# A change to a kernel

A Trainium2 kernel in raw Bass. Each change is traced through the code before it is run; then its result is given, and at the end why.

## The inputs

The reference program's inputs, by name, type and shape:

~~~text
L0_attn_x: float32 [8, 512, 128]
L0_attn_Wq: float32 [128, 128]
L0_attn_bq: float32 [128]
L0_attn_Wk: float32 [128, 128]
L0_attn_bk: float32 [128]
L0_attn_Wv: float32 [128, 128]
L0_attn_bv: float32 [128]
L0_attn_Wo: float32 [128, 128]
L0_attn_bo: float32 [128]
L0_ffn_W1: float32 [8, 128, 512]
L0_ffn_b1: float32 [8, 512]
L0_ffn_W2: float32 [8, 512, 128]
L0_ffn_b2: float32 [8, 128]
L0_ffn_Wr: float32 [128, 8]
L0_ffn_br: float32 [8]
L1_attn_Wq: float32 [128, 128]
L1_attn_Wk: float32 [128, 128]
L1_attn_Wv: float32 [128, 128]
L1_attn_Wo: float32 [128, 128]
L1_ffn_router_w: float32 [16, 128]
L1_ffn_router_b: float32 [16]
L1_ffn_w1: float32 [16, 128, 512]
L1_ffn_b1: float32 [16, 512]
L1_ffn_w2: float32 [16, 512, 128]
L1_ffn_b2: float32 [16, 128]
~~~

## The kernel

This version passes the check below. Parts that the changes do not touch are left out, as marked.

~~~python
from contextlib import ExitStack
import concourse.bass as bass
import numpy as np
from concourse import mybir
ALU = mybir.AluOpType
ACT = mybir.ActivationFunctionType
F32 = mybir.dt.float32
BF16 = mybir.dt.bfloat16
I32 = mybir.dt.int32
U32 = mybir.dt.uint32
AX_X = mybir.AxisListType.X
P = 128
D = 128
BATCHES, SEQ = 8, 512
TOKENS = BATCHES * SEQ
NT = TOKENS // P
GT = SEQ // P
NG = NT // GT
HEADS = 16
HD = D // HEADS
# ... lines 21 to 26 left out
MOE = [dict(E=E0, S=S0, tiles=TOKENS * 2 // (S0 * P) + E0 - 1), dict(E=E1, S=S1, tiles=E1)]
assert CAPACITY == S1 * P
SLOTS = max(m["tiles"] * m["S"] * P for m in MOE)
# ... lines 30 to 35 left out
FULL = tuple(-(-(2 * n * SEQ - E0 * (S0 * P - 1)) // (S0 * P)) for n in EARLY_BATCHES)
REST = tuple(MOE[0]["tiles"] - n for n in FULL)
FIRST_DONE = FULL[0] + 2 * E0 - 4
FILLS = 8
# ... lines 40 to 45 left out
SUBLAYERS = [FFN0, ATTN, FFN0, FFN1, LINATTN, FFN1]
PARTS = 3
PRODUCTS = PARTS * PARTS
QK_ROWS = PRODUCTS * HD
STACK = 96
M_ROW = QK_ROWS
HALF = 64
GROUPS = NG * 4
QK_RING = 4
HI_RING = 3
AHEAD = 2
V_RING = 3
EARLY = 8
# ... lines 59 to 64 left out
def constant_layout():
    at, out = 0, {}
    for name, n in [("ident", P), ("before", P), ("ones", P), ("tokid", NT), ("eoff", E1),
                    ("region", E1), ("tile", MOE[0]["tiles"]),
                    ("of_expert", E0), ("tile_at", 2), ("looked_up", 2),
                    ("trash", SLOTS // P), ("blockmask", D), ("headmask", HEADS),
                    ("rope_c", SEQ), ("rope_s", SEQ)]:
# ... lines 72 to 74 left out
def constants():
# ... lines 76 to 87 left out
    put("tile", np.arange(MOE[0]["tiles"]))
# ... lines 89 to 93 left out
    put("headmask", (p[:, None] // HD) == np.arange(HEADS)[None, :])
    inv = (1.0 / 10000.0 ** (np.arange(0, HD, 2) / HD)).astype(np.float32)
    ang = (np.arange(SEQ, dtype=np.float32)[:, None] * inv[None, :]).astype(np.float32).astype(np.float64)
    dim = p // HEADS
# ... lines 98 to 111 left out
def build(nc, x_in, cst_in, w_in, ex0_in, ex1_in, out):
# ... lines 113 to 116 left out
    with ctx:
# ... lines 118 to 130 left out
        XT = sb("XT", [P, 2, SEQ])
# ... lines 132 to 142 left out
        arena = sb("arena", [P, ARENA])
# ... lines 144 to 164 left out
        PL = cv([2, GT, E1])
# ... lines 166 to 171 left out
        ET = cv([MOE[0]["tiles"]], I32)
        MARK = cv([2], BF16)
        PICK = cv([max(REST) + max(REST) % 2], BF16)
        TS = cv([MOE[0]["tiles"]], I32)
# ... lines 176 to 193 left out
        QS = cv([QK_RING, 4, SEQ], BF16)
        KS = cv([QK_RING, 4, SEQ], BF16)
        QH = cv([HI_RING, 2, SEQ], BF16)
        KH = cv([HI_RING, 2, SEQ], BF16)
        PT = cv([2, 4, GT, SEQ])
        VA = cv([V_RING * GT, HEADS, HD + 1])
# ... lines 200 to 203 left out
        OT = cv([SEQ])
        RD = cv([GT, 4])
        AO = cv([GT, D])
        AT = cv([SEQ])
        QF = cv([2, SEQ])
        QT = cv([2, SEQ])
        QR = cv([2, SEQ])
        QP = cv([PARTS, 2, SEQ], BF16)
        cv = Carver()
        cv.at = behind
        LQM = cv([2, SEQ])
        LQE = cv([2, SEQ])
        LQF = cv([2, SEQ])
# ... lines 217 to 220 left out
        BD = cv([2, D + HEADS])
        LRD = cv([2, GT, HEADS])
        LDN = cv([2, GT, HEADS])
        LAO = cv([2, GT, D])
        LAT = cv([2, SEQ])
# ... lines 226 to 229 left out
        BUFS = [nc.dram_tensor("dispatched0", (E0 * REGION + SPARE, ROW), F32).ap(),
                nc.dram_tensor("dispatched1", (E1 * REGION, ROW), F32).ap()]
        YK = nc.dram_tensor("expert_out", (PAIRS + SLOTS, D), F32).ap()
        QKD = nc.dram_tensor("qk_products", (BATCHES, 2, PRODUCTS, P, SEQ), BF16).ap()
# ... lines 234 to 253 left out
        s_y, s_yc = sem("y_done"), sem("y_copied")
# ... lines 255 to 261 left out
        s_qd = sem("qk_parts_stored")
# ... lines 263 to 270 left out
        s_rot0, s_hi0, s_r10 = sem("first_half_roped"), sem("first_hi_half"), sem("first_rest1_half")
        s_mid0, s_lo0 = sem("first_mid_half"), sem("first_lo_half")
        s_va, s_fill = sem("v_copied"), sem("stack_filled")
        s_st = [sem(f"stack_in{r}") for r in range(QK_RING)]
        s_hi_in = [sem(f"upper_stack_in{r}") for r in range(HI_RING)]
        s_nmi = [sem(f"max_rows_in{r}") for r in range(QK_RING)]
        s_e, s_exp = sem("scores_done"), sem("exp_done")
        s_m, s_mr = sem("max_scores_done"), sem("max_done")
# ... lines 279 to 292 left out
        s_lmin, s_pl = sem("negative_part_ready"), sem("ranks_read")
        block = ctx.enter_context(nc.Block())
        def ffn_of(L):
            return sum(k in (FFN0, FFN1) for k in SUBLAYERS[:L])
        FFNS = [k for k in SUBLAYERS if k in (FFN0, FFN1)]
        def moe_of(f):
            return MOE[0 if FFNS[f] == FFN0 else 1]
        def first_kind(f):
            return sum(k == FFN0 for k in FFNS[:f])
        TILES0 = [sum(moe_of(j)["tiles"] for j in range(f)) for f in range(len(FFNS) + 1)]
        def rounds(f, r):
            return len(range(r, moe_of(f)["tiles"], RING))
        def rounds0(f, r):
            return sum(rounds(j, r) for j in range(f))
        def out_ring(S):
            return OUT_RING if S == S0 else RING
# ... lines 309 to 314 stand in the diff
            n = chunks_held(S)
            at = 2048 // n * (q % n)
            return PS[:, at:at + S * P]
        def fused(L):
            return L == 0 or SUBLAYERS[L - 1] in (FFN0, FFN1) and SUBLAYERS[L] in FUSED
        def under_attention(L):
            return L > 0 and SUBLAYERS[L - 1] == ATTN
        def hidden_route(L):
            return L > 0 and SUBLAYERS[L - 1] in (ATTN, LINATTN)
        def rows0(L):
            return NG * sum(k in (ATTN, LINATTN) for k in SUBLAYERS[:L])
        def routed_before(L):
            return NG * sum(k in (FFN0, FFN1) and not hidden_route(j) for j, k in enumerate(SUBLAYERS[:L]))
        def dispatched(L):
            return 16 * 2 * NT * sum(k in (FFN0, FFN1) and not under_attention(j)
                                     for j, k in enumerate(SUBLAYERS[:L + 1])) - 16 * 2 * GT * EARLY_BATCHES[0]
# ... lines 331 to 345 left out
        def _(sp):
# ... lines 347 to 360 left out
            def fetch(L, i, u):
                f = ffn_of(L)
                src = YK[0:PAIRS, :].rearrange("(k t p) c -> p k t c", k=2, p=P)
                if not (isinstance(i, int) and i == 0):
                    sp.wait_ge(s_comb, i * 2 + (f * NG + u - 1))
                for k in range(2):
                    sp.dma_start(YC[:, u, k], src[:, k, bass.ds(i * (2 * GT) + u * GT, GT), :])\
                      .then_inc(s_yin[u], 16)
            def fetches(L):
                for i in range(1, NG // 2):
                    fetch(L, i, 0)
                    fetch(L, i, 1)
            def store_queries(b, n):
                sp.dma_start(QKD[b, 0, PARTS * n:PARTS * n + PARTS].rearrange("a r t -> r a t"),
                             QP[:, :, 0, :]).then_inc(s_qd, 16)
# ... lines 376 to 381 stand in the diff
                    store_queries(0, n)
                sp.wait_ge(s_lo0, 2)
                for n in range(PARTS):
                    store_keys(0, n)
            def moe(L):
                if L and fused(L):
                    fetches(L - 1)
                f = ffn_of(L)
                m, T0 = moe_of(f), TILES0[ffn_of(L)]
                S, tiles, ex = m["S"], m["tiles"], ex_in[SUBLAYERS[L] == FFN1]
                buf = BUFS[0 if S == S0 else 1]
                def where(tau):
                    if S == S0:
                        row = sp.value_load(TS[0:1, bass.ds(tau, 1)], min_val=0, max_val=E0 * REGION + SPARE - S0 * P)
                        e = sp.value_load(ET[0:1, bass.ds(tau, 1)], min_val=0, max_val=E0 - 1)
# ... lines 397 to 423 left out
                def load(i, c):
                    tau, r = i * RING + c, c % RING
                    if S == S0 and tau == full - E0 // 2:
                        sp.wait_ge(s_tiles, first_kind(f) + 1)
                    if S == S0 and full - E0 // 2 <= tau < full:
                        for e in range(2):
                            clear_tail(2 * (tau - (full - E0 // 2)) + e)
                    if S == S0 and tau == full:
                        sp.wait_ge(s_tails, 16 * E0 * (first_kind(f) + 1))
                    if f == 0 and tau == full:
                        sp.wait_ge(s_spare, 16 * (SPARE // (S0 * P)))
                        sp.wait_ge(s_disp, dispatched(L))
                    if under_attention(L) and tau == full:
                        for u in range(2):
                            sp.wait_ge(s_batch[u], 16 * 2 * GT * (NG // 2))
                    row, e = where(tau)
                    sp.wait_ge(s_yc, T0 + tau - (RING - 1))
                    rows_in(r, row)
                    expert_in(r, e)
                    if L == 0 and tau == FIRST_DONE + RING:
                        for k in range(OUT_RING):
                            sp.wait_ge(s_yo[k], 16 * S * len(range(k, FIRST_DONE, OUT_RING)))
                        fetch(L, 0, 0)
                for r in range(RING):
                    row, e = where(r)
                    rows_in(r, row)
                    if S == S0:
                        expert_in(r, e)
                whole = tiles // RING - 1
                for i in range(0, whole):
                    for c in range(RING):
                        load(i, RING + c)
                for c in range(RING * (whole + 1), tiles):
# ... lines 457 to 462 stand in the diff
                    if L > 0:
                        fetch(L, 0, 0)
                    fetch(L, 0, 1)
            def linear(L):
                fetches(L - 1)
            def attention(L):
                def store(b):
                    sp.wait_ge(s_lo, b)
# ... lines 471 to 489 stand in the diff
                    for k in range(2):
                        sp.dma_start(QS[M_ROW + k:M_ROW + k + 1, r].rearrange("o h (a t) -> o (h a) t", t=P),
                                     NMT[16 * k:16 * k + 16, :]).then_inc(s_nmi[r], 16)
                def clear(e):
                    sp.dma_start(BUFS[1][e * REGION:e * REGION + CAPACITY, :].rearrange("(p r) c -> p r c", p=P),
                                 ZERO[:, 0:1, :].to_broadcast((P, S1, ROW))).then_inc(s_cleared, 16)
# ... lines 496 to 505 stand in the diff
                        fetch(L - 1, (b + 2) // 2, b % 2)
                    if 0 <= G - FIRST_CLEAR < E1:
                        clear(G - FIRST_CLEAR)
                    if g == 0 and b >= 0 and batch(b + 1):
                        store(b + 1)
            for L, kind in enumerate(SUBLAYERS):
                if kind in (FFN0, FFN1):
                    moe(L)
                elif kind == ATTN:
                    attention(L)
                else:
                    linear(L)
            L = len(SUBLAYERS) - 1
            res = out.rearrange("(t p) d -> p t d", p=P)
            src = YK[0:PAIRS, :].rearrange("(k t p) c -> p k t c", k=2, p=P)
            for c in range(NG // 2):
                cols = slice(c * 2 * GT, (c + 1) * 2 * GT)
                sp.dma_start(YF[:, 0, cols], src[:, 0, cols, :]).then_inc(s_yl[c], 16)
            for b in range(NG):
                cols = slice(b * GT, b * GT + GT)
# ... lines 526 to 529 left out
        def _(pool):
            nc.gpsimd.memset(ZERO[:, :, :], 0.0).then_inc(s_zero, 1)
            chain = Chain(pool, s_pool_chain)
            def moe(L):
                f = ffn_of(L)
                m, T0 = moe_of(f), TILES0[ffn_of(L)]
                S, tiles = m["S"], m["tiles"]
# ... lines 537 to 550 left out
                def fill(n):
# ... lines 552 to 555 left out
                    if n < QK_RING:
                        pool.memset(QS[64:STACK, n], 0.0).then_inc(s_fill, 1)
                    else:
                        pool.memset(KS[64:STACK, n - QK_RING], 1.0).then_inc(s_fill, 1)
                def fills_done(tau):
                    return min(max(0, (tau - FIRST_FILL + 1) // 2), FILLS)
                def scatter(i, c):
                    tau = i * RING + c
                    r = tau % out_ring(S)
                    pool.wait_ge(s_yc, T0 + tau + 1)
# ... lines 566 to 569 left out
                    if L == 0 and tau == FIRST_DONE + 2:
                        pool.wait_ge(s_st1, 1)
                        pool.wait_ge(s_fill, fills_done(tau))
                        chain(pool.memset(LN[:, 7, :], -0.5))
                        deviation(slice(0, GT)).then_inc(s_rs1, 1)
# ... lines 575 to 577 left out
                whole = tiles // RING
# ... lines 579 to 581 left out
                for c in range(RING * whole, tiles):
# ... lines 583 to 612 left out
            def attention(L):
                def deviations(b):
                    cols = slice(b * GT, b * GT + GT)
                    pool.wait_ge(s_st1, b + 1)
                    deviation(cols).then_inc(s_rs1, 1)
                def rotate(b):
# ... lines 619 to 621 left out
                    pool.tensor_tensor(QR[:, :, :], QF[:, :, :], QP[:, 0], ALU.subtract).then_inc(s_r1, 1)
                    pool.wait_ge(s_mid, b)
                    pool.tensor_tensor(QP[:, 2], QR[:, :, :], QP[:, 1], ALU.subtract).then_inc(s_lo, 1)
                pool.wait_ge(s_fill, FILLS)
                pool.wait_ge(s_st1, 1)
                chain(pool.memset(SUM[:, 0], 0.0))
                for b in range(-EARLY // 4, NG):
# ... lines 629 to 663 left out
            def route_tags(L, r):
                f, u, cols = ffn_of(L), r % 2, slice(r * GT, r * GT + GT)
# ... lines 666 to 670 left out
            def route_rows(L, r):
                f, u, t0 = ffn_of(L), r % 2, r * GT
                cols = slice(t0, t0 + GT)
# ... lines 674 to 686 left out
            def route_slots(L, r):
                f, u, E = ffn_of(L), r % 2, E0
                cols = slice(r * GT, r * GT + GT)
# ... lines 690 to 729 left out
        def _(act):
            def route(L):
                f, z = ffn_of(L), routed_before(L)
                def root(b):
                    cols = slice(b * GT, b * GT + GT)
# ... lines 735 to 748 left out
                def rows(b):
# ... lines 750 to 752 left out
                    act.activation(XT[:, b % 2, :], bank(b % 2), ACT.Copy).then_inc(s_fc, 1)
                def second_rows(b):
                    act.wait_ge(s_fx, z + b + 1)
                    act.activation(XR[:, 1, b * GT:b * GT + GT, 0:D], XR[:, 0, b * GT:b * GT + GT, 0:D], ACT.Copy)\
# ... lines 757 to 766 left out
            def moe(L):
                f = ffn_of(L)
                m, T0 = moe_of(f), TILES0[ffn_of(L)]
                S, tiles = m["S"], m["tiles"]
                func = ACT.Gelu_apprx_tanh if SUBLAYERS[L] == FFN0 else ACT.Gelu
                if not hidden_route(L):
                    route(L)
                act.wait_ge(s_gap, f + 1)
                act.activation(R1[:, 5, :], R1[:, 4, :], ACT.Exp).then_inc(s_ex, 1)
                def gelus(i, c):
                    tau, r = i * RING + c, c % RING
                    for q in range(FC):
                        act.wait_ge(s_h, tau * FC + (T0 * FC + q + 1))
                        if q == 0 and not (isinstance(i, int) and i == 0 and c < PAIR):
                            act.wait_ge(s_y, T0 + tau - (PAIR - 1))
                        act.activation(HT[:, c % PAIR, q, 0:S * P], hidden_chunk(S, q),
# ... lines 783 to 790 stand in the diff
                for i in range(0, whole):
                    for c in range(RING):
                        gelus(i, RING + c)
                for c in range(RING * (whole + 1), tiles):
                    gelus(0, c)
            def front_rows(L, b):
                act.wait_ge(s_tr, rows0(L) + b + 1)
                act.activation(XT[:, 0, :], bank(7), ACT.Copy).then_inc(s_xt, 1)
            def first_high():
# ... lines 800 to 810 stand in the diff
                    act.activation(QP[:, 0], QF[:, :, :], ACT.Copy).then_inc(s_hi, 1)
                def middle_part(b):
                    act.wait_ge(s_r1, b)
                    act.activation(QP[:, 1], QR[:, :, :], ACT.Copy).then_inc(s_mid, 1)
                def batch_rows(r, n=7):
                    act.wait_ge(s_tr2, r + 1)
                    act.activation(XT[:, 1, :], bank(n), ACT.Copy).then_inc(s_xt2, 1)
                def ranks(r, n=7):
                    act.wait_ge(s_rank, NG * ffn_of(L + 1) + r + 1)
                    act.activation(RKB[:, r % 2, :], bank(n, 0, GT * E0), ACT.Copy).then_inc(s_rk, 1)
                def last_deviation():
                    cols = slice((NG - 1) * GT, NG * GT)
                    act.wait_ge(s_v7, 1)
                    act.activation(LN[:, 8, cols], LN[:, 6, cols], ACT.Sqrt).then_inc(s_d7, 1)
                def last_rows():
                    rows = XRB[:, (NG - 1) % 2]
                    act.wait_ge(s_xs2, NG)
                    act.activation(rows[:, 1, :, 0:D], rows[:, 0, :, 0:D], ACT.Copy).then_inc(s_row, 1)
                def exp(G, j, k):
                    act.wait_ge(s_e, 16 * G + 4 * j + k + 1)
# ... lines 831 to 834 left out
                def values(G):
# ... lines 836 to 838 left out
                    act.activation(OT[:, :], bank(6), ACT.Copy).then_inc(s_ot, 1)
                def negmax(G):
                    act.wait_ge(s_nmp, G + 1)
                    if G > 0:
                        act.wait_ge(s_nmi[(G - 1) % QK_RING], 32 * ((G - 1) // QK_RING + 1))
                    act.activation(NMT[0:32, :], bank(7, 0, P)[0:32, :], ACT.Copy).then_inc(s_nmt, 1)
                def out_rows(b):
                    act.wait_ge(s_ap, b + 1)
                    act.activation(AT[:, :], bank(7), ACT.Copy).then_inc(s_at, 1)
                def step(G, j):
                    b, g = G // 4, G % 4
                    has_e = 0 <= G < GROUPS
                    if has_e:
# ... lines 852 to 854 left out
                    if j == 1 and 0 <= G + 1 < GROUPS:
                        negmax(G + 1)
                    if has_e:
# ... lines 858 to 860 left out
                    if j == 1 and G == GROUPS:
                        batch_rows(NG - 2, 0)
                    if j == 0 and G == GROUPS + 1:
                        ranks(NG - 2, 2)
                    if j == 2 and G == GROUPS + 2:
                        last_deviation()
                    if j == 3 and g == 2 and batch(b + 2):
                        front_rows(L, b + 2)
                    if has_e:
                        exp(G, j, 2)
                        exp(G, j, 3)
                    if j == 3 and 0 <= G - 1 < GROUPS:
                        values(G - 1)
                    if j == 2 and g == 1 and batch(b - 2) and b - 2 != NG - 2:
                        batch_rows(b - 2)
                        if b - 2 == NG - 1:
                            last_rows()
                    if j == 0 and g == 0 and batch(b + 1) and b + 1 > 0:
# ... lines 879 to 885 stand in the diff
            def linear(L):
                f = ffn_of(L + 1)
                def centre(rows, b, s, s_mid):
                    act.wait_ge(s, b + 1)
                    for j in range(GT):
                        t = b * GT + j
                        ins = act.activation(rows[:, j, 0:D], X[:, t, :], ACT.Identity, bias=LN[:, 8, t:t + 1])
                    ins.then_inc(s_mid, 1)
                def scale(rows, b, s_mid, s_in, s_out):
                    act.wait_ge(s_mid, b + 1)
                    act.wait_ge(s_in, b + 1)
                    for j in range(GT):
                        t = b * GT + j
                        ins = act.activation(rows[:, j, 0:D], rows[:, j, 0:D], ACT.Identity, scale=RSTD[:, t:t + 1])
                    ins.then_inc(s_out, 1)
# ... lines 901 to 906 left out
                def front_rows(b):
# ... lines 908 to 910 left out
                    act.activation(XT[:, 0, :], bank(0), ACT.Copy).then_inc(s_l1c, 1)
                def features(b):
# ... lines 913 to 921 left out
                    act.activation(LV[:, u, :, 0:D], kv[:, :, D:2 * D], ACT.Copy).then_inc(s_lv, 1)
# ... lines 923 to 926 left out
                def out_rows(b):
                    act.wait_ge(s_la, b + 1)
                    act.activation(LAT[:, b % 2], bank(7), ACT.Copy).then_inc(s_lat, 1)
# ... lines 930 to 933 left out
                def batch_rows(r):
# ... lines 935 to 937 left out
                    act.activation(XT[:, 1, :], bank(0), ACT.Copy).then_inc(s_l2c, 1)
                def second_rows(r):
                    act.wait_ge(s_l2x, r + 1)
                    act.activation(XR[:, 1, r * GT:r * GT + GT, 0:D], XR[:, 0, r * GT:r * GT + GT, 0:D], ACT.Copy)\
# ... lines 942 to 957 left out
            def second_experts(L):
# ... lines 959 to 962 left out
                for c in range(NG // 2):
                    cols = slice(c * 2 * GT, (c + 1) * 2 * GT)
# ... lines 965 to 979 left out
        def _(pe):
# ... lines 981 to 984 left out
            def tile_lookup(q, n, tiles):
                pe.wait_ge(s_tab, 2 * q + 2)
                pe.matmul(bank(n, 32, 32 + tiles), LOOK[:, 0, :], PICK[:, 0:tiles], start=True, stop=True)
                pe.matmul(bank(n, 96, 96 + tiles), LOOK[:, 1, :], PICK[:, 0:tiles], start=True, stop=True)\
# ... lines 989 to 1055 left out
            def moe(L):
                f = ffn_of(L)
                m, T0 = moe_of(f), TILES0[ffn_of(L)]
                E, S, tiles = m["E"], m["S"], m["tiles"]
# ... lines 1060 to 1072 left out
                def turn(i, c):
                    tau, r = i * RING + c, c % RING
                    pe.wait_ge(s_xp[r], i * 16 + 16 * (rounds0(f, r) + c // RING + 1))
                    if not (isinstance(i, int) and i == 0 and c == 0):
                        pe.wait_ge(s_xpc, T0 + tau)
# ... lines 1078 to 1080 left out
                def hidden(i, c):
                    tau, r = i * RING + c, c % RING
                    pe.wait_ge(s_we[r], i * 16 + 16 * (rounds0(f, r) + c // RING + 1))
                    pe.wait_ge(s_xpc, T0 + tau + 1)
                    for q in range(FC):
                        if not (isinstance(i, int) and i == 0 and c == 0 and q < chunks_held(S)):
                            pe.wait_ge(s_g, tau * FC + (T0 * FC + q + 1 - chunks_held(S)))
# ... lines 1088 to 1092 left out
                    if L == 0 and tau == FIRST_DONE + 6:
                        turn_first()
                    if L == 0 and tau == FIRST_DONE + 7:
                        project_first(0)
                    if L == 0 and tau == FIRST_DONE + 8:
                        project_first(1)
                def outputs(i, c):
                    tau, r = i * RING + c, c % RING
                    pe.wait_ge(s_g, tau * FC + (T0 * FC + FC))
                    if not (isinstance(i, int) and i == 0 and c == 0):
                        pe.wait_ge(s_yc, T0 + tau)
# ... lines 1104 to 1117 left out
                whole = (tiles - 2) // RING
# ... lines 1119 to 1126 left out
                for c in range(RING * whole + 1, tiles + 1):
                    if c + 1 < tiles:
                        turn(0, c + 1)
                    if c < tiles:
                        hidden(0, c)
                    outputs(0, c - 1)
            def attention(L):
# ... lines 1134 to 1148 left out
                def scores(G, j, k):
                    if G > 0 or j > 0 or k >= 2:
                        pe.wait_ge(s_exp, 16 * G + 4 * j + k - 1)
                    pe.matmul(bank(4 + k % 2), KS[0:STACK, G % QK_RING, j, P * k:P * k + P], QS[0:STACK, G % QK_RING, j, :],
                              start=True, stop=True).then_inc(s_e, 1)
                def maxima(G, j, w):
                    n = 2 * j + w
                    head, a, r, z = n // GT, n % GT, G % QK_RING, G % HI_RING
                    if 8 * G + n < 2:
                        pe.wait_ge(s_rope, 4)
                    if 8 * G + n >= 2:
                        pe.wait_ge(s_mr, 8 * G + n - 1)
                    pe.matmul(bank(2 * w), QS[0:HALF, r, head, P * a:P * a + P], KS[0:HALF, r, head, :],
                              start=True, stop=True)
                    pe.matmul(bank(2 * w + 1), QH[HALF:P, z, head, P * a:P * a + P], KH[HALF:P, z, head, :],
                              start=True, stop=True).then_inc(s_m, 1)
# ... lines 1165 to 1178 left out
                def negmax(G):
                    pe.wait_ge(s_nmf, G + 1)
                    pe.transpose(bank(7, 0, P)[0:32, :], NMF.rearrange("p a b -> p (a b)"), ident)\
                        .then_inc(s_nmp, 1)
# ... lines 1183 to 1205 left out
                    pe.wait_ge(s_xt2, r + 1)
                    for a in range(GT):
                        mm = pe.matmul(bank(n, E0 * a, E0 * a + E0), XT[:, 1, P * a:P * a + P], wt("r0"),
                                       start=True, stop=True)
                    mm.then_inc(s_lg, 1)
                def route_ranks(r, n=7):
                    pe.wait_ge(s_mask, NG * fr + r + 1)
                    m_ = MB[:, r % 2].rearrange("p a b -> p (a b)")[:, 0:GT * E0]
                    pe.matmul(bank(n, 0, GT * E0), before_bf[:, :], m_, start=True, stop=False)
                    for a in range(GT - 1):
                        pe.matmul(bank(n, E0 * (a + 1), E0 * GT).rearrange("p (a b) -> p a b", b=E0), ones_bf[:, :],
                                  m_[:, E0 * a:E0 * a + E0].unsqueeze(1).to_broadcast((P, GT - 1 - a, E0)),
                                  start=False, stop=False)
                    pe.matmul(bank(n, 0, GT * E0).rearrange("p (a b) -> p a b", b=E0), ones_bf[:, :],
                              SUM[:, r % 2, 0:E0].unsqueeze(1).to_broadcast((P, GT, E0)), start=False, stop=True)\
# ... lines 1221 to 1227 stand in the diff
                        scores(G, j, 0)
                        scores(G, j, 1)
                    if j == 0 and G == GROUPS:
                        pe.wait_ge(s_mr, 8 * GROUPS)
                        turn_rows(NG - 2, 0)
                    if j == 2 and G == GROUPS:
                        route_logits(NG - 2, 1)
                    if has_w:
                        weigh(G - 1, j)
                    if j == 0 and G == GROUPS + 1:
                        route_ranks(NG - 2, 2)
                    if j == 1 and G == GROUPS + 1:
                        pe.wait_ge(s_sum0, 2)
                        pe.matmul(bank(3, 0, E0), ones_bf[:, :], SUM[:, EARLY_BATCHES[1] % 2, 0:E0], start=True, stop=True)\
                          .then_inc(s_counts0, 1)
                    if j == 2 and G == GROUPS + 1:
                        tile_places(2, 3)
                    if j == 3 and G == GROUPS + 1:
                        tile_lookup(2, 3, FULL[1])
                    if has_e:
# ... lines 1248 to 1256 left out
                    if j == 0 and g == 2 and batch(b - 2) and b - 2 != NG - 2:
                        pe.wait_ge(*read)
                        route_logits(b - 2)
                        read = (s_lgc, NG * fr + b - 1)
                    if j == 1 and g == 2 and batch(b - 1):
                        pe.wait_ge(*read)
                        project(b - 1)
                        read = (s_od, b)
                    if j == 2 and g == 2 and batch(b + 2):
                        pe.wait_ge(*read)
                        turn_front(b + 2)
                        read = (s_xt, rows0(L) + b + 3)
                    if j > 0 and g == 3 and batch(b + 2):
                        pe.wait_ge(*read)
                        project_front(b + 2, j)
                        read = (s_rope, 4 * (b + 2) + j + 1)
# ... lines 1273 to 1279 stand in the diff
                        maxima(H, j, 0)
                        maxima(H, j, 1)
                    if j == 0 and 0 <= G + 1 < GROUPS:
                        pe.wait_ge(*read)
                        negmax(G + 1)
                        read = (s_nmt, G + 2)
                    if j == 1 and 0 <= G - 2 < GROUPS:
                        pe.wait_ge(*read)
                        turn_values(G - 2)
                        read = (s_td, G - 1)
                    if j == 3 and g == 1 and batch(b - 1):
                        pe.wait_ge(*read)
                        turn_out(b - 1)
                        read = (s_at, b)
                    if j == 3 and g == 2 and batch(b + 2):
# ... lines 1295 to 1302 left out
                for G in range(4 - EARLY, GROUPS + LATE):
                    for j in range(4):
                        read = step(G, j, read)
            def linear(L):
# ... lines 1307 to 1335 left out
                def numerators(b):
# ... lines 1337 to 1340 left out
                    for j in range(GT):
                        mm = pe.matmul(PS[:, 2560 + 256 * j:2560 + 256 * j + D + HEADS],
# ... lines 1343 to 1413 left out
        def _(dve):
# ... lines 1415 to 1440 left out
            def tile_marks(n, upper):
                chain(dve.tensor_tensor(RE[:, 3, :], bank(n, 0, E0), cst("of_expert"), ALU.mult))
                chain(dve.tensor_reduce(RE[:, 4, 0:1], RE[:, 3, :], AX_X, ALU.add))
                chain(dve.tensor_tensor(RE[:, 5, 0:1], RE[:, 4, 0:1], cst("tile_at")[:, upper:upper + 1], ALU.is_gt))
            def tile_picks(n, q, tiles):
                dve.tensor_scalar(PICK[:, 0:tiles], cst("tile")[:, 0:tiles], bank(n, 16, 17), RE[:, 5, 0:1],
# ... lines 1447 to 1453 left out
            def full_tiles(n, bk):
# ... lines 1455 to 1462 left out
                tile_rows(bk, q, slice(0, full), s_tiles0)
            def route(L):
# ... lines 1465 to 1506 left out
                def choose(b):
                    u, n, cols = b % 2, NG * f + b + 1, slice(b * GT, b * GT + GT)
# ... lines 1509 to 1537 left out
                def place(b):
                    u, cols = b % 2, slice(b * GT, b * GT + GT)
# ... lines 1540 to 1560 left out
                    dve.tensor_copy(before_bf[:, :], cst("before"))
# ... lines 1562 to 1610 left out
            def rest_first(w):
                dve.wait_ge(s_hi0, w + 1)
                dve.tensor_tensor(QR[:, w, :], QF[:, w, :], QP[:, 0, w, :], ALU.subtract).then_inc(s_r10, 1)
            def low_first(w):
                dve.wait_ge(s_mid0, w + 1)
                dve.tensor_tensor(QP[:, 2, w, :], QR[:, w, :], QP[:, 1, w, :], ALU.subtract).then_inc(s_lo0, 1)
# ... lines 1617 to 1626 left out
            def moe(L):
                f = ffn_of(L)
                m, T0 = moe_of(f), TILES0[ffn_of(L)]
                E, S, tiles = m["E"], m["S"], m["tiles"]
# ... lines 1631 to 1635 left out
                def rest_of_tiles(part):
# ... lines 1637 to 1646 left out
                    if part == 2:
                        tile_rows(7, q, slice(FULL[first_kind(f)], tiles), s_tiles)
# ... lines 1649 to 1670 left out
                def tile_in(i, c):
                    tau = i * RING + c
                    dve.wait_ge(s_xpt, T0 + tau + 1)
                    if not (isinstance(i, int) and i == 0 and c < PAIR):
                        dve.wait_ge(s_h, (tau - (PAIR - 1)) * FC + T0 * FC)
                    dve.tensor_copy(XPT[:, c % PAIR, 0:S * P], PS[:, 2048:2048 + S * P]).then_inc(s_xpc, 1)
                def tile_out(i, c, steps):
                    tau, r_ = i * RING + c, c % RING
                    o = tau % out_ring(S)
                    rows = slice(S * o, S * o + S)
# ... lines 1681 to 1691 left out
                    dve.wait_ge(s_y, T0 + tau + 1)
                    dve.tensor_tensor(YS[:, rows, :], PS[:, 3072:3072 + S * P].rearrange("p (a b) -> p a b", a=S),
                                      WE[:, r_, WROW - D:WROW].unsqueeze(1).to_broadcast((P, S, D)), ALU.add)\
                       .then_inc(s_yc, 1)
# ... lines 1696 to 1701 left out
                    if E == E0 and tau == 7:
                        softmax_gates()
                    if E == E0 and tau == 8:
                        halved_gates()
                    if L == 0 and tau == FIRST_DONE + 2:
                        combine_front(L + 1, 0, 0)
                        combine_front(L + 1, 0, 1)
                    if L == 0 and tau == FIRST_DONE + 4:
                        norm_front(L + 1, 0)
                    if L == 0 and tau == FIRST_DONE + 6:
                        rope(0, 0)
                        rope(0, 1)
                    if L == 0 and tau == FIRST_DONE + 7:
                        rope(0, 2)
                        rope(0, 3)
# ... lines 1717 to 1722 stand in the diff
                for c in range(1, RING + 1):
                    tile_in(0, c + 1)
                    tile_out(0, c - 1, chain)
                for i in range(1, whole):
                    for c in range(1, RING + 1):
                        tile_in(i, c + 1)
                        tile_out(i, c - 1, chain)
                for c in range(RING * whole + 1, tiles + 1):
                    if c + 1 < tiles:
                        tile_in(0, c + 1)
                    tile_out(0, c - 1, chain)
                if L == len(SUBLAYERS) - 1:
                    combine_last(L)
            def attention(L):
                def values_front(b):
# ... lines 1738 to 1741 left out
                    dve.tensor_tensor(VA[:, t0:t0 + GT, :, 0:HD],
                                      bank(7).rearrange("p (t h d) -> p t h d", t=GT, h=HEADS),
                                      wt("bv").rearrange("p (h d) -> p h d", h=HEADS).unsqueeze(1)
                                      .to_broadcast((P, GT, HEADS, HD)), ALU.add).then_inc(s_va, 1)
                def maxima(G, j, w):
                    n = 2 * j + w
                    head, a = n // GT, n % GT
                    dve.wait_ge(s_m, 8 * G + n + 1)
                    dve.tensor_reduce(MX[:, G % 2, head:4:2, a],
                                      PS[:, 1024 * w:1024 * w + 1024].rearrange("p (a b) -> p a b", a=2),
                                      AX_X, ALU.max).then_inc(s_mr, 1)
                def negmax(G):
                    mx = MX[:, G % 2].rearrange("p a b -> p (a b)")
                    dve.wait_ge(s_mr, 8 * G + 8)
                    if G > 0:
                        dve.wait_ge(s_nmp, G)
                    chain(dve.tensor_scalar(NMB[:, :], mx, -1.0, None, ALU.mult))
                    chain(dve.tensor_copy(NMF[:, 0, :], NMB[:, :]))
                    dve.scalar_tensor_tensor(out=NMF[:, 1, :], in0=mx, scalar=-1.0, in1=NMB[:, :],
                                             op0=ALU.mult, op1=ALU.subtract).then_inc(s_nmf, 1)
                def normalised(G):
# ... lines 1763 to 1768 left out
                    dve.tensor_tensor(AO.rearrange("p a (h d) -> p a h d", h=HEADS)[:, :, 4 * gg:4 * gg + 4, :],
# ... lines 1770 to 1798 left out
                def choose(r, part, bk=7):
                    E, u, n = E0, r % 2, NG * ffn_of(L + 1) + r + 1
                    cols = slice(r * GT, r * GT + GT)
# ... lines 1802 to 1815 left out
                        dve.wait_ge(s_lg, n)
                        dve.tensor_tensor(lg, bank(bk, 0, GT * E).rearrange("p (a b) -> p a b", a=GT),
                                          wt("rb0").rearrange("p (a b) -> p a b", a=GT), ALU.add).then_inc(s_lgc, 1)
                        dve.wait_ge(s_lgc, n)
                        largest(0, lg)
                    if part == 1:
                        if r > 0:
                            dve.wait_ge(s_slot, n - 1)
                        first(0)
                    if part == 2:
                        chain(dve.scalar_tensor_tensor(out=w[2], in0=oh[0], scalar=NEG, in1=lg,
                                                       op0=ALU.mult, op1=ALU.add))
                        largest(1, w[2])
                    if part == 3:
                        first(1)
                        m_ = MB[:, u].rearrange("p a b -> p (a b)")[:, 0:GT * E].rearrange("p (a b) -> p a b", a=GT)
# ... lines 1832 to 1838 stand in the diff
                        combine_front(L, b + 2, 1)
                    if j == 3 and g == 1 and batch(b + 2):
                        norm_front(L, b + 2)
                    if j == 1 and g == 2 and batch(b - 1):
                        residual(b - 1)
                        if b == NG:
                            last_rows()
                    if j == 2 and G == GROUPS:
                        for part in range(4):
                            choose(NG - 2, part, 1)
                    if j == 2 and g == 2 and batch(b - 2) and b - 2 != NG - 2:
                        choose(b - 2, 1)
# ... lines 1851 to 1865 stand in the diff
                        choose(b - 2, 0)
                    if j == 0 and g == 3 and batch(b - 2) and b - 2 != NG - 2:
# ... lines 1868 to 1877 stand in the diff
                for G in range(4 - EARLY, GROUPS + LATE):
                    for j in range(4):
                        step(G, j)
                dve.wait_ge(s_od, NG)
            def linear(L):
                f, E = ffn_of(L + 1), E1
                for k in range(2):
                    dve.tensor_scalar(XR[:, k, :, D], cst("tokid"), TAG * (f + 1) + k * TOKENS, None, ALU.add)\
                       .then_inc(s_dve, 1)
                    chain.n += 1
                chain(dve.memset(SUM[:, 0], 0.0))
                chain(dve.memset(LV[:, :, :, D:D + 1], 1.0))
                def gather(b, k):
                    g = ffn_of(L - 1)
                    if k == 0:
# ... lines 1893 to 1923 left out
                def by_head(b):
                    dve.wait_ge(s_kv, b + 1)
                    dve.tensor_tensor(BD[:, b % 2, 0:D], bank(4, 0, D), cst("blockmask"), ALU.mult)
                    dve.tensor_scalar(BD[:, b % 2, D:D + HEADS], cst("headmask"), bank(4, D, D + 1), None, ALU.mult)\
                       .then_inc(s_bd, 1)
                def divide(b):
# ... lines 1930 to 1932 left out
                    chain(dve.tensor_scalar(LDN[:, u], num[:, :, D:D + HEADS], 1e-6, None, ALU.add))
                    chain(dve.reciprocal(LRD[:, u], LDN[:, u]))
                    dve.tensor_tensor(LAO[:, u].rearrange("p a (h d) -> p a h d", h=HEADS),
                                      num[:, :, 0:D].rearrange("p a (h d) -> p a h d", h=HEADS),
                                      LRD[:, u].unsqueeze(3).to_broadcast((P, GT, HEADS, HD)), ALU.mult)\
# ... lines 1938 to 1949 left out
                def choose(r):
                    u, n, cols = r % 2, NG * f + r + 1, slice(r * GT, r * GT + GT)
# ... lines 1952 to 1973 left out
                def place(r):
                    n, cols = NG * f + r + 1, slice(r * GT, r * GT + GT)
# ... lines 1976 to 2010 left out
STORES = 16 * 2 * PARTS
FUSED = (ATTN, FFN1, LINATTN)
LOADS = 16 * 2
def kernel(**inputs):
# ... lines 2015 to 2023 left out
    by_dim = np.arange(D).reshape(HEADS, HD).T.reshape(-1)
# ... lines 2025 to 2057 left out
    return r.results[0]["out"].reshape(BATCHES, SEQ, D)
~~~

## The check

Each version is built for the chip and then run in the instruction-level simulator with its race detector on. The run must end, and the outputs must be finite and agree with the reference within bounds. A version can fail by a data race, a semaphore race, a deadlock, NaN or inf, wrong values, a read of memory that it has not written, or a refusal by the build. The simulator fills memory that was never written with NaN and refuses most reads of bytes that still belong to an earlier tile.

## Change 1, to the kernel above

~~~diff
--- before.py
+++ after.py
@@ -309,6 +309,8 @@
         def scattered0(f, r):
             return sum(len(range(r, moe_of(j)["tiles"], out_ring(moe_of(j)["S"]))) * moe_of(j)["S"] * 16
                        for j in range(f) if r < out_ring(moe_of(j)["S"]))
+        def maxima_of(G):
+            return {4 - EARLY: 0, -AHEAD: -1}.get(G, G + AHEAD)
         def chunks_held(S):
             return 4 if S * P <= 512 else 2
         def hidden_chunk(S, q):
@@ -376,6 +378,19 @@
             def store_keys(b, n):
                 sp.dma_start(QKD[b, 1, PARTS * n:PARTS * n + PARTS].rearrange("a r t -> r a t"),
                              QP[:, n, 1, :].unsqueeze(1).to_broadcast((P, PARTS, SEQ))).then_inc(s_qd, 16)
+            def load_stacks(G):
+                b, g, r, z = G // 4, G % 4, G % QK_RING, G % HI_RING
+                q, k = [QKD[b, w].rearrange("a (d h) t -> (a d) (h t)", h=HEADS) for w in range(2)]
+                own = slice(4 * g * SEQ, 4 * (g + 1) * SEQ)
+                upper = slice((4 * g + 2) * SEQ, 4 * (g + 1) * SEQ)
+                if G >= HI_RING:
+                    sp.wait_ge(s_m, 8 * (G - HI_RING) + 8)
+                if G >= QK_RING:
+                    sp.wait_ge(s_e, 16 * (G - QK_RING) + 16)
+                sp.dma_start(QS[0:QK_ROWS, r].rearrange("r h t -> r (h t)"), q[:, own]).then_inc(s_st[r], 16)
+                sp.dma_start(KS[0:QK_ROWS, r].rearrange("r h t -> r (h t)"), k[:, own]).then_inc(s_st[r], 16)
+                sp.dma_start(QH[HALF:P, z].rearrange("r h t -> r (h t)"), q[0:HALF, upper]).then_inc(s_hi_in[z], 16)
+                sp.dma_start(KH[HALF:P, z].rearrange("r h t -> r (h t)"), k[0:HALF, upper]).then_inc(s_hi_in[z], 16)
             def store_first():
                 sp.wait_ge(s_lo0, 1)
                 for n in range(PARTS):
@@ -457,6 +472,10 @@
                     load(0, c)
                 if L == 0:
                     store_first()
+                    sp.wait_ge(s_yc, T0 + tiles)
+                    sp.wait_ge(s_fill, FILLS)
+                    sp.wait_ge(s_qd, STORES)
+                    load_stacks(0)
                 for r in range(OUT_RING):
                     sp.wait_ge(s_yo[r], scattered0(f + 1, r))
                 if L + 1 < len(SUBLAYERS):
@@ -471,19 +490,6 @@
                     for n in range(PARTS):
                         store_queries(b, n)
                         store_keys(b, n)
-                def load(G):
-                    b, g, r, z = G // 4, G % 4, G % QK_RING, G % HI_RING
-                    q, k = [QKD[b, w].rearrange("a (d h) t -> (a d) (h t)", h=HEADS) for w in range(2)]
-                    own = slice(4 * g * SEQ, 4 * (g + 1) * SEQ)
-                    upper = slice((4 * g + 2) * SEQ, 4 * (g + 1) * SEQ)
-                    if G >= HI_RING:
-                        sp.wait_ge(s_m, 8 * (G - HI_RING) + 8)
-                    if G >= QK_RING:
-                        sp.wait_ge(s_e, 16 * (G - QK_RING) + 16)
-                    sp.dma_start(QS[0:QK_ROWS, r].rearrange("r h t -> r (h t)"), q[:, own]).then_inc(s_st[r], 16)
-                    sp.dma_start(KS[0:QK_ROWS, r].rearrange("r h t -> r (h t)"), k[:, own]).then_inc(s_st[r], 16)
-                    sp.dma_start(QH[HALF:P, z].rearrange("r h t -> r (h t)"), q[0:HALF, upper]).then_inc(s_hi_in[z], 16)
-                    sp.dma_start(KH[HALF:P, z].rearrange("r h t -> r (h t)"), k[0:HALF, upper]).then_inc(s_hi_in[z], 16)
                 def max_rows(G):
                     r = G % QK_RING
                     sp.wait_ge(s_nmt, G + 1)
@@ -496,10 +502,10 @@
                 sp.wait_ge(s_fill, FILLS)
                 for G in range(-EARLY, GROUPS):
                     b, g = G // 4, G % 4
-                    if 0 <= G + 3 < GROUPS:
+                    if 0 < G + 3 < GROUPS:
                         if g == 1:
                             sp.wait_ge(s_qd, STORES * (b + 2))
-                        load(G + 3)
+                        load_stacks(G + 3)
                     if 0 <= G + 1 < GROUPS:
                         max_rows(G + 1)
                     if g == 0 and 2 <= b + 2 < NG:
@@ -783,8 +789,10 @@
                                        func, bias=WE[:, r, 2 * DFF + q:2 * DFF + q + 1]).then_inc(s_g, 1)
                     if L == 0 and tau == FIRST_DONE + 6:
                         front_rows(L + 1, 0)
-                    if L == 0 and tau == tiles - 1:
+                    if L == 0 and tau == FIRST_DONE + 10:
                         first_high()
+                    if L == 0 and tau == FIRST_DONE + 12:
+                        first_middle()
                 for c in range(RING):
                     gelus(0, c)
                 whole = tiles // RING - 1
@@ -800,11 +808,11 @@
                 for w in range(2):
                     act.wait_ge(s_rot0, w + 1)
                     act.activation(QP[:, 0, w, :], QF[:, w, :], ACT.Copy).then_inc(s_hi0, 1)
+            def first_middle():
+                for w in range(2):
+                    act.wait_ge(s_r10, w + 1)
+                    act.activation(QP[:, 1, w, :], QR[:, w, :], ACT.Copy).then_inc(s_mid0, 1)
             def attention(L):
-                def first_middle():
-                    for w in range(2):
-                        act.wait_ge(s_r10, w + 1)
-                        act.activation(QP[:, 1, w, :], QR[:, w, :], ACT.Copy).then_inc(s_mid0, 1)
                 def high_part(b):
                     act.wait_ge(s_rot, b)
                     act.wait_ge(s_qd, STORES * b)
@@ -879,7 +887,6 @@
                         high_part(b + 1)
                     if j == 1 and g == 0 and batch(b + 1) and b + 1 > 0:
                         middle_part(b + 1)
-                first_middle()
                 for G in range(4 - EARLY, GROUPS + LATE):
                     for j in range(4):
                         step(G, j)
@@ -1221,7 +1228,7 @@
                       .then_inc(s_rank, 1)
                 def step(G, j, read):
                     b, g = G // 4, G % 4
-                    has_e, has_m, has_w = 0 <= G < GROUPS, 0 <= G + AHEAD < GROUPS, 0 <= G - 1 < GROUPS
+                    has_e, has_m, has_w = 0 <= G < GROUPS, 0 <= maxima_of(G) < GROUPS, 0 <= G - 1 < GROUPS
                     if has_e:
                         if j == 0:
                             pe.wait_ge(s_nmi[G % QK_RING], 32 * (G // QK_RING + 1))
@@ -1273,7 +1280,7 @@
                     if has_e:
                         scores(G, j, 3)
                     if has_m:
-                        H = G + AHEAD
+                        H = maxima_of(G)
                         if j == 0:
                             pe.wait_ge(s_st[H % QK_RING], LOADS * (H // QK_RING + 1))
                             pe.wait_ge(s_hi_in[H % HI_RING], LOADS * (H // HI_RING + 1))
@@ -1717,6 +1724,12 @@
                     if L == 0 and tau == FIRST_DONE + 8:
                         turn_first(0)
                         turn_first(1)
+                    if L == 0 and tau == FIRST_DONE + 10:
+                        rest_first(0)
+                        rest_first(1)
+                    if L == 0 and tau == FIRST_DONE + 12:
+                        low_first(0)
+                        low_first(1)
                 tile_in(0, 0)
                 tile_in(0, 1)
                 whole = (tiles - 2) // RING
@@ -1832,7 +1845,8 @@
                         dve.tensor_tensor(m_, oh[0], oh[1], ALU.add).then_inc(s_mask, 1)
                 def step(G, j):
                     b, g = G // 4, G % 4
-                    has_m = 0 <= G + AHEAD < GROUPS
+                    H = maxima_of(G)
+                    has_m = 0 <= H < GROUPS
                     if j == 1 and g == 0 and batch(b + 1):
                         values_front(b + 1)
                     if j == 1 and g == 1 and batch(b + 2):
@@ -1851,15 +1865,15 @@
                     if g == 3 and batch(b + 2):
                         rope(b + 2, j)
                     if has_m:
-                        maxima(G + AHEAD, j, 0)
+                        maxima(H, j, 0)
                     if j == 1 and 0 <= G - 2 < GROUPS:
                         normalised(G - 2)
                     if j == 2 and G == GROUPS + 1:
                         full_tiles(2, 3)
                     if has_m:
-                        maxima(G + AHEAD, j, 1)
+                        maxima(H, j, 1)
                     if j == 3 and has_m:
-                        negmax(G + AHEAD)
+                        negmax(H)
                     if j == 1 and g == 0 and batch(b + 2):
                         combine_front(L, b + 2, 0)
                     if j == 3 and g == 1 and batch(b - 2) and b - 2 != NG - 2:
@@ -1868,10 +1882,6 @@
                         choose(b - 2, 2)
                     if j == 2 and g == 3 and batch(b - 2) and b - 2 != NG - 2:
                         choose(b - 2, 3)
-                rest_first(0)
-                rest_first(1)
-                low_first(0)
-                low_first(1)
                 dve.wait_ge(s_yc, TILES0[ffn_of(L)])
                 dve.memset(bank(6), 0.0).then_inc(s_av0, 1)
                 chain(dve.memset(VA[:, :, :, HD:HD + 1], 1.0))
~~~

### Trace

1. Hunks in diff order.
- `maxima_of(G)`: new index map for the max pass.
- SP `load_stacks(G)`: the old local `load`, lifted out unchanged (QS, KS, QH, KH, `s_st`, `s_hi_in`).
- SP `moe`, L == 0: after `store_first()`, waits on `s_yc`, `s_fill`, `s_qd`, then `load_stacks(0)`.
- SP `attention`: local `load` removed; guard becomes `0 < G + 3`.
- ACT `gelus`: `first_high` moves from `tiles - 1` to FIRST_DONE + 10; `first_middle` is added at FIRST_DONE + 12 and leaves `attention` (QP[:,0], QP[:,1], QR).
- PE `step`: `has_m` and `H` use `maxima_of` (banks 0 to 3).
- DVE `tile_out`: `rest_first` at +10, `low_first` at +12, removed from `attention` (QR, QP[:,2]).
- DVE `step`: `H = maxima_of(G)` for `maxima` and `negmax` (MX, NMB, NMF).

2. `maxima_of` by hand, with EARLY 8 and AHEAD 2. The dictionary is {-4: 0, -2: -1}. G = -4 gives 0; G = -3 gives -1, so no pass; G = -2 gives -1, no pass; G = -1 gives 1; G = 0 gives 2; G = 29 gives 31; G = 30 gives 32, outside GROUPS = 32. Each group 0..31 occurs once and in order on both PE and DVE, so the counts 8·G + n of `s_m` and `s_mr` keep their meaning.

3. Does SP still load each group once? `load_stacks(0)` runs in `moe(0)`. In the attention loop G = -3 is now skipped (0 < 0 is false), G = -2 loads 1, and G = 28 loads 31. The skipped trip held `sp.wait_ge(s_qd, STORES * (b + 2))` with b = -1, that is STORES. The same wait now stands before `load_stacks(0)` on the same queue. Group 4 is loaded at G = 1 (b = 0), which still waits for 2·STORES. The order closes.

4. Is QKD for batch 0 complete before it is read? `store_first` issues three query stores after `s_lo0` 1 and three key stores after `s_lo0` 2. Six DMAs at 16 give 96, and STORES = 16·2·3 = 96. Only the full sum passes, and no other QKD store is issued by then. The Trainium skill states that a DMA's data has landed only at its full increment; the wait demands that of all six.

5. Do rows 64 to 71 of QS and KS collide with the Pool fills on 64:STACK? `sp.wait_ge(s_fill, FILLS)` precedes the load and demands all eight fills. The rows from M_ROW = 72 come later through `max_rows(0)` at G = -1. Closed.

6. Can the new SP waits deadlock? `s_yc >= T0 + tiles` needs every `tile_out` of sublayer 0. All SP loads for those tiles are already issued, and `fetch(0, 0, 0)` was issued inside `load`. `s_qd` needs only the six stores. The later `s_yo` waits and `fetch(L, 0, 1)` are needed by DVE's `combine_front` in attention, not by any `tile_out` of this sublayer. No cycle.

7. ACT and DVE hooks, with F for FIRST_DONE. DVE's `turn_first` runs after `tile_out(F+8)`. ACT finishes `gelus(F+10)`, then waits on `s_rot0`; `tile_out(F+8)` needs `outputs(F+8)`, hence gelus up to F+8. DVE's `rest_first` in `tile_out(F+10)` waits on `s_hi0`, supplied right after `gelus(F+10)`, which `outputs(F+10)` needs anyway.

8. ACT's `first_middle` after `gelus(F+12)` waits on `s_r10` from `tile_out(F+10)`. PE order is turn(F+12), hidden(F+11), outputs(F+10), turn(F+13), hidden(F+12), so outputs(F+10) precedes the hidden work that gelus(F+12) needs. DVE does tile_in(F+12) before tile_out(F+10), and its `s_h` wait reaches only earlier hidden tiles. DVE's `low_first` at F+12 waits on `s_mid0`, whose source ACT has already passed gelus(F+12). No cycle.

9. Do the tiles F+10 and F+12 exist? FIRST_DONE is FULL[0] + 2·E0 - 4, and E0, S0 and EARLY_BATCHES are left out. A missing hook at F+12 would leave `s_lo0` at 0 and hang SP. The values cannot be formed; the passing code shows only that F+8 is reached. This stays a residual risk.

10. Data of the parts: QF half w is copied into QP[:,0,w] (`s_hi0`), QR[:,w] is formed after `s_hi0`, QP[:,1,w] after `s_r10`, QP[:,2,w] after `s_mid0`. Every RAW pair carries a semaphore per half. `store_first` reads all three parts only after `low_first`, the end of that chain.

11. Do QR and QP[:,1:3] alias live expert buffers, now that they are written earlier? In the version before the change, `first_middle` followed the last gelu and `rest_first` stood before `dve.wait_ge(s_yc, ...)`, so nothing held them behind the last scatters, and QP[:,1] was not held behind the last PE reads of HT. They therefore already coexisted with those buffers. QP and QF lie in the same run of carves, and QP[:,0] was already written during the expert tiles.

12. Does `load_stacks(0)` overwrite arena bytes still in use? QS and KS are partly memset by Pool during the expert tiles, so they lie outside the rings. QH and KH might overlap expert buffers: `s_yc >= tiles` ends the use of XPT, HT, WE and the DVE writes of YS. The scatters out of YS end only with `s_yo`, whose wait now comes after. Whether QH or KH shares bytes with YS is in left-out carve lines, so no finding follows.

13. PSUM banks 0 to 3 in the first max pass: hidden chunks of sublayer 0 use PS[:, 0:2048] when four are held. PE `maxima(0,0,0)` waits on `s_st[0]` and `s_hi_in[0]` for 32 each, which come after SP's `s_yc` wait; all gelus have read by then. `s_rope` 4 guards the first projections, which lie in banks 5 and 7.

14. PE against DVE from G = -4: `maxima` at n >= 2 waits for `s_mr` n - 1; DVE supplies in the same j order, with `values_front(0)` and `combine_front` between. That interleaving matches steady steps such as G = 0. DVE `negmax(0)` needs `s_mr` 8 in its own step; PE `negmax(0)` is at G = -1, j = 0, before DVE `negmax(1)` at G = -1, j = 3 waits for `s_nmp` 1. MX half 0 is next written at G = 0, after that use. Ring reuse holds: group 3 waits for `s_m` 8.

15. Forecast: no printed line shows a fault. The riskiest new access is `load_stacks(0)` ahead of the `s_yo` waits; for the tile buffers and banks it is closed by `sp.wait_ge(s_yc, T0 + tiles)`, with the YS overlap and the existence of tile F+12 left as the remaining doubts. A pass is expected.

Verdict before the run: it passes the check (chance of passing: 80 in 100).

### Result

The version passed the check.

## Why change 1 passed

A near version failed with a data race:

~~~text
RaceCondition: Single-core race (core 0)
WRITE(arena) without proper synchronization with prior op WRITE(arena) which is Pool instruction #151, but this WRITE is only synchronized with Pool instructions through #143. The current op is SDMA packets on HWDGE queue of SP (qSPDynamicHW) engines 0,1,2,3,4,5,6,7,8,9,10,11 (#108 on engine 0).
Prior Instruction I-3632 :  PL Memset out=[dt.bfloat16@arena_set+5094440:[[79360, 32], [1, 2048]]] mode=Const constant=16256  update:S[stack_filled]++1
[cut]
~~~

From that version to this one:

~~~diff
--- before.py
+++ after.py
@@ -474,4 +474,5 @@
                     store_first()
                     sp.wait_ge(s_yc, T0 + tiles)
+                    sp.wait_ge(s_fill, FILLS)
                     sp.wait_ge(s_qd, STORES)
                     load_stacks(0)
~~~

The easiest place to break is `load_stacks(0)`, now issued inside `moe` at L == 0. It writes `KS[0:QK_ROWS, r]`, 72 partitions, while Pool's `pool.memset(KS[64:STACK, n - QK_RING], 1.0)` writes partitions 64 to 95. Partitions 64 to 71 are written by both, so the memset must finish first; otherwise key rows could be replaced by 1.0.

Before the change every load followed `sp.wait_ge(s_fill, FILLS)` at the head of SP's attention loop. That wait still stands there, but the moved load is ahead of it. The same line, placed before `load_stacks(0)`, restores the order: eight increments cover all eight fills.

The near version differs only by that line. Its message names a Pool memset, I-3632, on 32 partitions of 2048 elements, with constant 16256, which is bf16 1.0, updating `stack_filled`; hence a fill of `KS`. SP was synchronized with Pool only through #143, short of #151. The later write runs on engines 0 to 11; the Trainium skill's rule gives 72 rows the divisor 12, so it is likely the `KS` load into slot 0. The waits on `s_yc` and `s_qd` did not reach that fill. The rule comes from the message and the code: two writers of the same bytes issued by different engines need a semaphore between them.

On a chip. No chip run of this version is shown, and a pass in the simulator leaves that open.

The trace in hindsight. The forecast was right, and step 5 decided it: "`sp.wait_ge(s_fill, FILLS)` precedes the load and demands all eight fills" is the very line the near version lacks.

Step 11 is false in "QP[:,1] was not held behind the last PE reads of HT". Before the change `first_middle` waited on `s_r10` from `rest_first`, which followed every `tile_out` on the DVE queue, and each had waited for `s_y` at `T0 + tau + 1`. So its argument that the buffers already coexisted fails for HT.

Steps 7, 9, 11 and 12 rested on left-out lines. The passing run settles, in the simulator, that tile F+12 is reached and that the feared YS and HT overlaps cause no reported race.

To carry over. When a load is hoisted ahead of the loop it stood in, list the waits at that loop's head and check that each, such as one on another engine's fill of overlapping partitions, is met before the load's new place.
